# A change to a kernel

A Trainium2 kernel in raw Bass. Each change is traced through the code before it is run; then its result is given, and at the end why.

## The inputs

From the reference program:

~~~python
kernel_name = 'mk_prb_d2_jaxref_r8_fa9b73'
~~~

The reference program's inputs, by name, type and shape:

~~~text
L0_attn_x: float32 [4, 1024, 128]
L0_attn_Wqkv: float32 [128, 384]
L0_attn_bqkv: float32 [384]
L0_attn_Wout: float32 [128, 128]
L0_attn_bout: float32 [128]
L0_ffn_wqkv: float32 [24, 128]
L0_ffn_w1: float32 [8, 704, 128]
L0_ffn_w2: float32 [8, 128, 352]
L1_attn_W_in: float32 [128, 512]
L1_attn_conv_k: float32 [4, 128, 256]
L1_attn_conv_b: float32 [256]
L1_attn_W_x: float32 [256, 96]
L1_attn_W_dt: float32 [64, 256]
L1_attn_b_dt: float32 [256]
L1_attn_A_log: float32 [256, 16]
L1_attn_D: float32 [256]
L1_attn_W_out: float32 [256, 128]
L1_ffn_w_gate: float32 [352, 128]
L1_ffn_w_up: float32 [352, 128]
L1_ffn_w_down: float32 [128, 352]
~~~

## The kernel

This version passes the check below. Parts that the changes do not touch are left out, as marked.

~~~python
from contextlib import ExitStack
import numpy as np
import concourse.bass as bass
from concourse import mybir
F32 = mybir.dt.float32
BF16 = mybir.dt.bfloat16
I32 = mybir.dt.int32
U32 = mybir.dt.uint32
ALU = mybir.AluOpType
ACT = mybir.ActivationFunctionType
AX = mybir.AxisListType
P = 128
B, N = 4, 1024
TILES = N // P
HALF = N // 2
HEADS, DH = 16, 8
BAND = 64
NPAD = N + 2 * BAND
SETS = 4
HPS = HEADS // SETS
EXPERTS, F = 8, 352
CH = [(0, 128), (128, 128), (256, 96)]
DI, NST, DTR, TAPS = 256, 16, 64, 4
BLK = 16
NEG = -1.0e30
R_VALID = 9 * DH
R_MAX = R_VALID + 1
K_QK = R_VALID + 1
K_ALL = R_MAX + 3
def program(nc, x, Wqkv, bqkv, Wout, bout, wr, w1, w2, W_in, conv_k, conv_b, W_x, W_dt, b_dt, A_log, Dp, W_out,
            w_gate, w_up, w_down, out):
    parts_d = nc.dram_tensor("parts_d", [2, 3, P, N], BF16, kind="Internal").ap()
    maxp_d = nc.dram_tensor("maxp_d", [3 * HPS, N], BF16, kind="Internal").ap()
    b_d = nc.dram_tensor("b_d", [NST, N], F32, kind="Internal").ap()
    with ExitStack() as ctx:
        def sb(name, shape, dt=F32, where=ctx):
            return where.enter_context(nc.sbuf_tensor(name, shape, dt))
# ... lines 38 to 41 left out
        wqkv_s = sb("wqkv_s", [P, 3 * P])
# ... lines 43 to 46 left out
        wdx_s = sb("wdx_s", [P, 2, DI])
        wbc_in = sb("wbc_in", [P, 2, 3, 2 * NST])
        wo2_s = sb("wo2_s", [P, 2, P])
        wguT = sb("wguT", [P, 2 * F])
        wdT = sb("wdT", [P, 3, P])
        sel = sb("sel", [96, 2 * NST], BF16)
        ident = sb("ident", [P, P])
        identb = sb("identb", [P, P], BF16)
        minus = sb("minus", [P, P], BF16)
        minus_bc = sb("minus_bc", [96, 2, 96], BF16)
# ... lines 57 to 62 stand in the diff
        bo_b = sb("bo_b", [P, P])
        cb_s = sb("cb_s", [P, 2])
        bdt_s = sb("bdt_s", [P, 2])
        D_s = sb("D_s", [P, 2])
        A_s = sb("A_s", [P, 2, NST])
        iota8 = sb("iota8", [P, EXPERTS])
        eps_s = sb("eps_s", [P, 1])
        one_s = sb("one_s", [P, 1])
        x0 = sb("x0", [P, TILES, P])
        x1 = sb("x1", [P, TILES, P])
        xq = sb("xq", [P, TILES, P])
# ... lines 74 to 80 stand in the diff
        delta = sb("delta", [P, 2, N])
        du = sb("du", [P, 2, N])
        bcp = sb("bcp", [96, N], BF16)
        carry = sb("carry", [P, 2, NST])
        x_in = sb("x_in", [P, TILES, P])
        xn0 = sb("xn0", [P, TILES, P])
        stats = sb("stats", [P, TILES, 6])
        mv = [sb(f"mv{k}", [P, TILES, 2]) for k in range(2)]
        std = [sb(f"std{k}", [P, TILES]) for k in range(2)]
        rstd = [sb(f"rstd{k}", [P, TILES]) for k in range(2)]
# ... lines 91 to 99 left out
        with ExitStack() as sec:
            pt = [sb(f"pt{i}", [P, HPS, 2, P], F32, sec) for i in range(2)]
            negmax = sb("negmax", [P, TILES, HPS], F32, sec)
            nmr = sb("nmr", [P, TILES, HPS], F32, sec)
            nmp = sb("nmp", [P, TILES, 3, HPS], BF16, sec)
            nmT = sb("nmT", [3 * HPS, N], BF16, sec)
            turned = sb("turned", [P, HALF], F32, sec)
            rden = sb("rden", [P, HALF // 32], F32, sec)
            att = sb("att", [P, SETS, N], F32, sec)
# ... lines 109 to 116 left out
        with ExitStack() as sec:
            xn1 = sb("xn1", [P, TILES, P], F32, sec)
            xnT1 = sb("xnT1", [P, TAPS - 1 + N], F32, sec)
            bc = sb("bc", [96, N], F32, sec)
            bch = [sb(f"bch{i}", [96, N], BF16, sec) for i in range(2)]
            tqx = sb("tqx", [P, N], F32, sec)
            part = [sb(f"part{a}", [P, 3, N], BF16, sec) for a in range(2)]
# ... lines 124 to 151 left out
        ps = ctx.enter_context(nc.psum_tensor("ps", [P, 8, 512], F32))
        def bank(i, n=1):
            return ps[:, i:i + n, :].rearrange("p a b -> p (a b)")
        S = {name: sem(name) for name in SIGNALS}
# ... lines 156 to 160 left out
        def settle(eng):
            eng.sem_inc(S["settled"], 1)
        def barrier(eng, k):
            eng.sem_inc(S["section"], 1)
            eng.wait_ge(S["section"], 5 * k)
            settle(eng)
        def sections(eng, M, T, C):
# ... lines 168 to 183 left out
                M(j + 2, j + 1)
                barrier(eng, 9 + 3 * j)
            T(B - 1, B - 2, None)
            barrier(eng, 3 * B + 1)
            C(None, B - 1)
            barrier(eng, 3 * B + 2)
            M(None, B - 1)
            barrier(eng, 3 * B + 3)
            T(None, B - 1, None)
# ... lines 193 to 198 stand in the diff
            return y[g][:, :] if tb == 0 else du[:, g, 0:HALF]
        late_h = [xn0[:, 4 * g:4 * g + 4, :].rearrange("p i d -> p (i d)") for g in range(2)]
        def late_product(b0, n_, g):
            if n_ % 2 == 0:
                return delta[:, g, 0:HALF]
            if b0 is None:
                return pt[1][:, 2 * g:2 * g + 2, :, :].rearrange("p h j q -> p (h j q)")
            return xq[:, 4 * g:4 * g + 4, :].rearrange("p i d -> p (i d)")
        def late_output(n_, g):
# ... lines 208 to 227 left out
        def rounding(dve, chain, v, t):
            chain(dve.tensor_scalar(t.bitcast(I32), v.bitcast(I32), 0x7F800000, None, ALU.bitwise_and))
            chain(dve.tensor_scalar(t, t, 1.0, 1.5 * 2.0 ** 22, ALU.max, ALU.mult))
            chain(dve.scalar_tensor_tensor(out=v, in0=v, scalar=1.0 - 2.0 ** -24, in1=t, op0=ALU.mult, op1=ALU.add))
        def quantise(dve, chain, src, v, t, am, ri, n, least):
# ... lines 233 to 235 left out
            chain(dve.tensor_tensor(v3, src3, ri.unsqueeze(2).broadcast_to([P, n, BLK]), ALU.mult))
            rounding(dve, chain, v, t)
            chain(dve.tensor_tensor(v, v, t, ALU.subtract))
            chain(dve.tensor_tensor(v3, v3, am.unsqueeze(2).broadcast_to([P, n, BLK]), ALU.mult))
        @block.sync
        def _(sp):
# ... lines 242 to 244 left out
            def edge_rows():
                sp.wait_ge(S["rowset"], 3)
                sp.wait_ge(S["pad"], 2)
                for s in range(2):
                    k3 = ks[s]
                    sp.dma_start(qs[s][R_VALID:R_VALID + 1, :, :], ones_row[0:1, 0:N].unsqueeze(1).broadcast_to([1, HPS, N])).then_inc(S["rowdma"], 16)
                    sp.dma_start(k3[R_VALID:R_VALID + 1, :, :], rows[0:1, :].unsqueeze(1).broadcast_to([1, HPS, NPAD])).then_inc(S["rowdma"], 16)
                    for j in range(3):
                        sp.dma_start(k3[R_MAX + j:R_MAX + j + 1, :, :], ones_row[0:1, :].unsqueeze(1).broadcast_to([1, HPS, NPAD])).then_inc(S["rowdma"], 16)
# ... lines 254 to 266 left out
            def stack(a, s):
                for j in range(3):
                    src = parts_d[a, j, s * HPS * DH:(s + 1) * HPS * DH, :].rearrange("(h c) t -> c h t", c=DH)
                    for r in range(3):
                        row = (j * 3 + r if a == 0 else r * 3 + j) * DH
                        dst = qs[s % 2][row:row + DH, :, :] if a == 0 else ks[s % 2][row:row + DH, :, BAND:BAND + N]
                        sp.dma_start(dst, src).then_inc(S["stack_in"], 16)
            def load_b(b1, t, dst):
                tb, n_ = divmod(t, NST)
                w = b1 * 2 + tb
                for g in range(2):
                    sp.wait_ge(*product_made(w, n_ - RING, g))
                    settle(sp)
                sp.dma_start(dst, b_d[n_:n_ + 1, tb * HALF:(tb + 1) * HALF].broadcast_to([P, HALF]))\
# ... lines 281 to 286 left out
            def heads_out(b0):
                for a in range(2):
                    sp.wait_ge(S["hi_r"], b0 * 2 + a + 1)
                    settle(sp)
                    sp.wait_ge(S["mid_r"], b0 * 2 + a + 1)
                    settle(sp)
                    sp.wait_ge(S["lo_r"], b0 * 2 + a + 1)
                    settle(sp)
                    sp.dma_start(parts_d[a].rearrange("j p n -> p j n"), part[a][:, :, :]).then_inc(S["part_out"], 16)
                sp.wait_ge(S["part_out"], b0 * 32 + 32)
                settle(sp)
            def store_b(b1):
                sp.wait_ge(S["bc_r"], b1 * 2 + 1)
                settle(sp)
                sp.dma_start(b_d, bc[0:NST, :]).then_inc(S["b_out"], 16)
                sp.wait_ge(S["b_out"], b1 * 16 + 16)
                settle(sp)
                for t in range(RING):
                    load_b(b1, t, bs[t % RING][:, :])
            def M(b0, b1):
# ... lines 307 to 313 left out
                if b0 is not None:
                    sp.wait_ge(S["stack_in"], b0 * 16 * 72 + 16 * 36)
                    settle(sp)
            def T(b0, b1, ahead):
# ... lines 318 to 322 left out
                for s in range(SETS):
                    if b0 is not None:
                        v = b0 * SETS + s
                        sp.wait_ge(S["nmT_r"], nth("nmT_r", v))
                        settle(sp)
                        sp.dma_start(maxp_d, nmT[:, :]).then_inc(S["mp_out"], 16)
                        sp.wait_ge(S["mp_out"], v * 16 + 16 + 1)
                        settle(sp)
                        sp.dma_start(qs[s % 2][R_MAX:R_MAX + 3, :, :], maxp_d.rearrange("(j h) n -> j h n", j=3)).then_inc(S["mp_in"], 16)
                        sp.wait_ge(S["mp_in"], v * 16 + 16)
                        settle(sp)
                        if s == 1:
                            for s2 in range(2, 4):
                                sp.wait_ge(S["pv_p"], nth("pv_p", (b0 * SETS + s2 - 2) * TILES + TILES - 1))
                                settle(sp)
# ... lines 338 to 340 left out
                                settle(sp)
                            if b1 is not None:
                                sp.wait_ge(S["hqT_p"], nth("hqT_p", b1 * TILES + TILES - 1))
                                settle(sp)
                                for t in range(EARLY + 2, 2 * NST):
                                    load_b(b1, t, late_b(b0, t))
                if b1 is not None:
                    sp.wait_ge(S["fin_r"], b1 + 1)
                    settle(sp)
                    dst = out[b1:b1 + 1, :, :] if isinstance(b1, int) else out[bass.ds(b1, 1), :, :]
                    sp.dma_start(dst.rearrange("o (i p) d -> p (o i) d", p=P), x1[:, :, :]).then_inc(S["o_out"], 16)
                    if b0 is None:
                        sp.wait_ge(S["o_out"], b1 * 16 + 16)
                        settle(sp)
            sections(sp, M, T, C)
        @block.gpsimd
        def _(pool):
            n = 0
            def c(ins):
                nonlocal n
                n += 1
                ins.then_inc(S["cst"], 1)
                pool.wait_ge(S["cst"], n)
            c(pool.memset(ident[:, :], 0.0))
            c(pool.affine_select(out=ident[:, :], in_=ident[:, :], compare_op=ALU.not_equal, fill=1.0, base=0,
                                 pattern=[[-1, P]], channel_multiplier=1))
            c(pool.tensor_copy(identb[:, :], ident[:, :]))
            c(pool.memset(minus[:, :], 0.0))
            c(pool.affine_select(out=minus[:, :], in_=minus[:, :], compare_op=ALU.not_equal, fill=-1.0, base=0,
                                 pattern=[[-1, P]], channel_multiplier=1))
# ... lines 371 to 373 left out
                    c(pool.tensor_copy(minus_bc[r:r + 32, j, r:r + 32], minus[r:r + 32, r:r + 32]))
            c(pool.memset(mask_q[:, :], 0.0))
            c(pool.affine_select(out=mask_q[:, :], in_=mask_q[:, :], compare_op=ALU.is_ge, fill=NEG, base=0,
                                 pattern=[[1, 2 * P]], channel_multiplier=-1))
            c(pool.affine_select(out=mask_q[:, :], in_=mask_q[:, :], compare_op=ALU.is_ge, fill=NEG, base=2 * BAND,
                                 pattern=[[-1, 2 * P]], channel_multiplier=1))
            for r in (0, BAND):
                c(pool.tensor_copy(mask_h[r:r + BAND, :], mask_q[r:r + BAND, r:r + 3 * BAND]))
            c(pool.memset(mask_k[:, :], 0.0))
            c(pool.affine_select(out=mask_k[:, 0:P], in_=mask_k[:, 0:P], compare_op=ALU.is_ge, fill=NEG, base=0,
# ... lines 384 to 389 stand in the diff
            c(pool.iota(iota8[:, :], pattern=[[1, EXPERTS]], base=0, channel_multiplier=0, allow_small_or_imprecise_dtypes=True))
            c(pool.memset(sel[:, :], 0.0))
            for j in range(3):
                c(pool.affine_select(out=sel[:, :], in_=sel[:, :], compare_op=ALU.not_equal, fill=1.0, base=-32 * j,
                                     pattern=[[-1, 2 * NST]], channel_multiplier=1))
            c(pool.memset(wout_s[:, :, :], 0.0))
            c(pool.memset(xnT[:, :], 0.0))
            c(pool.memset(vaug[:, :, :, DH:DH + 1], 1.0))
            assert n == N_CST
            for s in range(2):
                pool.memset(ks[s][:, :, :], 0.0).then_inc(S["pad"], 1)
            pool.memset(rows[:, :], 0.0).then_inc(S["rowset"], 1)
            pool.memset(ones_row[:, :], 1.0).then_inc(S["rowset"], 1)
            pool.wait_ge(S["rowset"], 2)
            pool.memset(rows[:, 0:BAND], NEG)
            pool.memset(rows[:, BAND + N:NPAD], NEG).then_inc(S["rowset"], 1)
            for name, k in CREDIT.items():
                pool.sem_inc(S[name], k)
            def add(b0, b1, t, g):
                tb, n_ = divmod(t, NST)
                if b0 is None:
# ... lines 411 to 413 left out
                if n_ == 0:
                    pool.wait_ge(S["ud_r"], w * 2 + g + 1)
                else:
                    pool.wait_ge(S["y_r"], nth("y_r", 2 * (w * NST + n_ - 1) + g))
                o = sum_of(tb, g)
                pool.tensor_tensor(o, o, hc[g][n_ % 2][:, :] if t < EARLY else late_output(n_, g), ALU.add).then_inc(S["y_r"], 1)
                if n_ == NST - 1:
                    pool.wait_ge(S["y_r"], nth("y_r", 2 * (w * NST + n_) + g))
                    pool.tensor_tensor(u[:, g, tb * HALF:(tb + 1) * HALF], o, sres[:, g, tb * HALF:(tb + 1) * HALF], ALU.mult).then_inc(S["yg_r"], 1)
            def make(b0, b1, t, g):
                tb, n_ = divmod(t, NST)
                w = b1 * 2 + tb
                pool.wait_ge(S["b_in"][n_ % RING], 16 * (w * (NST // RING) + n_ // RING + 1))
                pool.wait_ge(S["h_s"], nth("h_s", 2 * (w * NST + n_ - 2) + g))
                pool.tensor_tensor(dBu[g][n_ % 2][:, :] if t < EARLY else late_product(b0, n_, g), du[:, g, tb * HALF:(tb + 1) * HALF],
                                   bs[n_ % RING][:, :] if t < EARLY else late_b(b0, t), ALU.mult).then_inc(S[("dBu0_r", "dBu1_r")[g]], 1)
            def C(b0, b1):
                if b1 is not None:
                    if not (isinstance(b1, int) and b1 == 0):
                        pool.wait_ge(S["o_out"], b1 * 16)
                        settle(pool)
                    pool.tensor_copy(x1[:, :, :], x0[:, :, :]).then_inc(S["x1_r"], 1)
                    pool.wait_ge(S["x1_r"], b1 + 1)
                    pool.wait_ge(S["u_r"], b1 * 4 + 2)
                    settle(pool)
                    pool.wait_ge(S["dl_r"], b1 * 2 + 1)
                    pool.tensor_tensor(du[:, :, 0:HALF], delta[:, :, 0:HALF], u[:, :, 0:HALF], ALU.mult).then_inc(S["du0_r"], 1)
                    pool.wait_ge(S["du0_r"], b1 + 1)
                    for g in range(2):
                        make(b0, b1, 0, g)
            def M(b0, b1):
                if b1 is None:
                    return
                for t in range(EARLY):
                    for g in range(2):
                        if t:
                            add(b0, b1, t - 1, g)
                        if t + 1 < EARLY:
                            make(b0, b1, t + 1, g)
                for g in range(2):
                    add(b0, b1, EARLY - 1, g)
# ... lines 455 to 457 left out
            def T(b0, b1, ahead):
# ... lines 459 to 463 left out
                def each(v):
                    return v.unsqueeze(2).broadcast_to([P, 2 * F // BLK, BLK])
# ... lines 466 to 479 left out
                if b0 is not None:
# ... lines 481 to 484 left out
                    both(add, EARLY)
                    back(0)
                    back(1)
                    both(add, EARLY + 1)
# ... lines 489 to 492 left out
                    for t in range(EARLY + 2, 2 * NST):
                        for g in range(2):
                            add(b0, b1, t, g)
# ... lines 496 to 508 left out
        def _(act):
# ... lines 510 to 519 left out
            for dst, src in (
                (wqkv_s[:, :], Wqkv), (win_x[:, :], W_in[:, 0:DI]), (wg_s[:, :], W_in[:, DI:2 * DI]), (conv_s[:, :, :], conv_k.rearrange("t i o -> i t o")),
# ... lines 522 to 524 left out
                (bv_b[:, :], bqkv[2 * P:3 * P].unsqueeze(0).broadcast_to([P, P])),
                (bo_b[:, :], bout.unsqueeze(0).broadcast_to([P, P])),
# ... lines 527 to 532 left out
            act.wait_ge(S["cst"], N_CST)
            for h in range(HPS):
                act.dma_start(wout_s[32 * h:32 * h + DH, :, :], Wout.rearrange("(s h c) n -> h c s n", h=HPS, c=DH)[h]).then_inc(S["w_in"], 16)
# ... lines 536 to 566 left out
            act.activation(A_s[:, :, :], al_s[:, :, :], ACT.Exp).then_inc(S["a_neg"], 1)
# ... lines 568 to 581 left out
            def C(b0, b1):
# ... lines 583 to 589 left out
                def dt_exp(h):
                    act.wait_ge(S["z_r"], b1 * 4 + 2 * h + 2)
                    act.activation(delta[:, :, h * HALF:(h + 1) * HALF], delta[:, :, h * HALF:(h + 1) * HALF], ACT.Exp).then_inc(S["ex_r"], 1)
# ... lines 593 to 602 left out
                if b0 is not None:
                    for h in range(2):
                        act.wait_ge(S["xnT_p"], b0 * 2 + h + 1)
                        act.copy(xnT[:, BAND + h * HALF:BAND + (h + 1) * HALF], bank(h)).then_inc(S["xnT_r"], 1)
# ... lines 607 to 614 left out
                if b0 is not None:
                    head_part(0, 1)
                    act.wait_ge(S["rexp_i"], b0 + 1)
                    act.activation(pr[:, :, :, :], pr[:, :, :, :], ACT.Exp).then_inc(S["rexp_o"], 1)
# ... lines 619 to 636 left out
                if b0 is not None:
                    act.wait_ge(S["two_i"], b0 + 1)
                    act.activation(pw[0][:, :], pw[0][:, :], ACT.Exp).then_inc(S["two_o"], 1)
# ... lines 640 to 651 left out
            def M(b0, b1):
                def decay(t, g):
# ... lines 654 to 658 left out
                    act.activation(decay_bank(g), delta[:, g, tb * HALF:(tb + 1) * HALF], ACT.Exp,
                                   scale=A_s[:, g, n_:n_ + 1]).then_inc(S["dA_r"], 1)
# ... lines 661 to 665 left out
                def through(tb):
                    for g in range(2):
                        if tb:
                            act.wait_ge(*product_made(b1 * 2, NST - 1, g))
                        act.mul(sum_of(tb, g), u[:, g, tb * HALF:(tb + 1) * HALF], D_s[:, g:g + 1]).then_inc(S["ud_r"], 1)
# ... lines 671 to 681 left out
                        keep(t, 1)
                        if t == NST - 1 and b0 is not None and b1 is not None:
                            through(1)
            def T(b0, b1, ahead):
                def minus_max(s):
                    v = b0 * SETS + s
                    act.wait_ge(S["nmT_p"], nth("nmT_p", v))
                    act.wait_ge(S["mp_out"], v * 16 + 1)
                    act.copy(nmT[:, :], bank(5).bitcast(BF16)[0:3 * HPS, :]).then_inc(S["nmT_r"], 1)
                def probs(s, i, par):
# ... lines 692 to 698 stand in the diff
                    n_ = t % NST
                    w = (b1 * 2 + 1) * NST + n_
                    act.wait_ge(S["h_s"], nth("h_s", 2 * w + g - 1))
                    act.activation(late_banks(b0)[0], delta[:, g, HALF:N], ACT.Exp, scale=A_s[:, g, n_:n_ + 1]).then_inc(S["dA_r"], 1)
                def first_pass(s):
                    if b1 is None:
                        return
                    for i in range(TILES):
                        j, f = i % 2, b1 * TILES + i
                        if b0 is None and s == 0 and i < 6:
                            late_decay(EARLY + i // 2, i % 2)
                        if s == 0:
# ... lines 711 to 715 left out
                            act.activation(tg[j][:, :], bank((6, 4)[j])[:, 0:F], ACT.Tanh, scale=0.5).then_inc(S["tg_r"], 1)
# ... lines 717 to 759 left out
        def _(pe):
            pe.wait_ge(S["cst"], N_CST)
# ... lines 762 to 805 left out
            def up(b0, k, gate):
# ... lines 807 to 815 left out
                pe.matmul(bank((2, 6)[k % 2] if gate else k % 2)[0:m, :], w1T[:, k // 3, gate * F + f0:gate * F + f0 + m],
                          xnT[:, BAND + tb * HALF:BAND + (tb + 1) * HALF], start=True, stop=True).then_inc(S["g_p" if gate else "a_p"], 1)
            def C(b0, b1):
# ... lines 819 to 839 left out
                def bc_less(j):
                    pe.wait_ge(S["bh_r"], b1 * 2 + j + 1)
                    for h in range(2):
                        t = pe.matmul(bank(h)[0:96, :], minus_bc[:, j, :], bch[j][:, h * HALF:(h + 1) * HALF],
                                      start=False, stop=True, skip_group_check=True)
                    t.then_inc(S["bc_p"], 1)
                def to_heads(a):
                    for h in range(2):
                        t = pe.matmul(bank(6 + h), wqkv_s[:, a * P:(a + 1) * P], xnT[:, BAND + h * HALF:BAND + (h + 1) * HALF],
                                      start=True, stop=True)
                    t.then_inc(S["qk_p"], 1)
                def heads_less(a, j):
                    pe.wait_ge(S[("hi_r", "mid_r")[j]], b0 * 2 + a + 1)
                    for h in range(2):
                        t = pe.matmul(bank(6 + h), minus[:, :], part[a][:, j, h * HALF:(h + 1) * HALF], start=False, stop=True, skip_group_check=True)
                    t.then_inc(S["qk_m"], 1)
                if b0 is not None:
                    turn(0, b0, "xnT_p")
                    pe.wait_ge(S["xnT_r"], b0 * 2 + 2)
# ... lines 859 to 868 stand in the diff
                    turn(1, b1, "xnT1_p")
                if b0 is not None:
# ... lines 871 to 877 stand in the diff
                    conv(0, 0)
                if b0 is not None:
                    heads_less(0, 1)
                if b1 is not None:
                    conv(1, 0)
                if b0 is not None:
                    pe.wait_ge(S["lo_r"], b0 * 2 + 1)
                    to_heads(1)
                if b1 is not None:
                    pe.wait_ge(S["xnT1_r"], b1 * 2 + 2)
                    conv(0, 1)
                if b0 is not None:
# ... lines 890 to 896 stand in the diff
                if b1 is not None:
                    conv(1, 1)
                    dt(1)
                    b_and_c()
                    pe.wait_ge(S["z_r"], b1 * 4 + 2)
                    gates(0)
                    bc_less(0)
                    if b0 is not None:
                        pe.wait_ge(S["lo_r"], b0 * 2 + 2)
                    gates(1)
# ... lines 907 to 910 left out
            def spread_c(b1, t, o):
# ... lines 912 to 914 left out
                pe.matmul(o, sel[:, NST + n_:NST + n_ + 1].broadcast_to([96, P]),
                          bcp[:, tb * HALF:(tb + 1) * HALF], start=True, stop=True).then_inc(S["cc_p"], 1)
            def add(b0, b1, t):
# ... lines 918 to 925 left out
            def M(b0, b1):
# ... lines 927 to 940 left out
                for e in range(2 * EXPERTS):
                    ts = steps(e) if b1 is not None else ()
                    up(b0, 3 * e, 1)
                    if len(ts) > 0:
                        spread_c(b1, ts[0], bank(4))
                        add(b0, b1, ts[0] - 1)
# ... lines 947 to 951 left out
                    if len(ts) > 1:
                        spread_c(b1, ts[1], bank(4))
                        add(b0, b1, ts[1] - 1)
# ... lines 955 to 960 left out
                if b1 is not None:
                    add(b0, b1, EARLY - 1)
                    if b0 is None:
                        pe.wait_ge(S["y_r"], nth("y_r", 2 * (b1 * 2 * NST + EARLY) - 1))
                for s in range(4):
                    down(2 * EXPERTS - 1, s)
            def T(b0, b1, ahead):
                def scores_q(s, i):
                    if b0 is None:
                        return
                    pe.wait_ge(S["max_r"], nth("max_r", (b0 * SETS + s) * TILES + i - 2))
                    for h in range(HPS):
# ... lines 973 to 979 stand in the diff
                                      skip_group_check=True)
                    t.then_inc(S["s1_p"], 1)
                def gate_turn(i):
                    f = b1 * TILES + i
                    pe.wait_ge(S["xqT_r"], nth("xqT_r", f - 2))
                    pe.transpose(bank(5)[:, (i % 2) * P:(i % 2 + 1) * P], xq[:, i, :], ident[:, :]).then_inc(S["xqT_p"], 1)
                def gate(i):
                    f = b1 * TILES + i
                    pe.wait_ge(S["xqT_r"], nth("xqT_r", f))
# ... lines 989 to 1013 left out
                def late_down():
# ... lines 1015 to 1020 left out
                    t.then_inc(S["ld_p"], 1)
                def first_pass(s):
                    if s >= 2 and b0 is not None:
                        pe.wait_ge(S["stack_in"], b0 * 16 * 72 + 16 * 18 * (s + 1))
                        pe.wait_ge(S["p_r"], nth("p_r", (b0 * SETS + 1) * TILES + TILES - 1))
# ... lines 1026 to 1030 left out
                    for i in range(TILES):
# ... lines 1032 to 1039 left out
                        if b0 is None and i % 2 == 0:
                            spread_c(b1, EARLY + i // 2, late_banks(b0)[1])
                            if i:
                                add(b0, b1, EARLY + i // 2 - 1)
# ... lines 1044 to 1047 left out
                def turn_max(s):
# ... lines 1049 to 1053 left out
                        pe.wait_ge(S[name], nth(name, b1 * TILES + TILES - 1))
                    pe.wait_ge(S["nmT_r"], nth("nmT_r", v - 1))
                    pe.wait_ge(S["nm_lo"], v + 1)
                    for i in range(TILES):
                        t = pe.transpose(bank(5).bitcast(BF16)[0:3 * HPS, i * P:(i + 1) * P],
                                         nmp[:, i, :, :].rearrange("p j h -> p (j h)"), identb[:, :])
                    t.then_inc(S["nmT_p"], 1)
                def second_pass(s):
                    if b0 is None:
                        return
# ... lines 1064 to 1075 stand in the diff
                        if i % 4 == 0:
                            if s % 2 == 0:
                                pe.wait_ge(S["nmT_r"], nth("nmT_r", b0 * SETS + s + 1))
# ... lines 1079 to 1088 stand in the diff
                    if b1 is not None and s == 0:
                        pe.wait_ge(S["hb_r"], nth("hb_r", b1 * TILES + TILES - 1))
                    if b1 is not None and s == 2:
                        pe.wait_ge(S["hqT_r"], nth("hqT_r", b1 * TILES + TILES - 1))
                        pe.wait_ge(S["res_r"], nth("res_r", b1 * TILES + TILES - 1))
                    late = {(0, 0): 0, (1, 0): 1, (2, 0): 2, (2, 4): 3, (3, 0): 4, (3, 4): 5}
                    scores_k(0)
                    for i in range(TILES):
                        if b1 is not None and (s, i) in late:
                            spread_c(b1, EARLY + late[s, i], late_banks(b0)[1])
# ... lines 1099 to 1103 left out
                if b0 is None:
                    first_pass(0)
                    for t in range(EARLY + 4, 2 * NST):
                        spread_c(b1, t, late_banks(b0)[1])
                        add(b0, b1, t - 1)
                    add(b0, b1, 2 * NST - 1)
# ... lines 1110 to 1134 left out
        def _(dve):
# ... lines 1136 to 1148 left out
            def spread_of(k, src, at, link):
# ... lines 1150 to 1152 left out
                settle(dve)
# ... lines 1154 to 1185 left out
            def C(b0, b1):
                link0, n0 = chain("link0", None if b0 is None else b0 * N_LINK0)
                link1, n1 = chain("link1", None if b1 is None else b1 * N_LINK1)
                def least_z(h):
                    dve.wait_ge(S["dt_p"], b1 * 2 + h + 1)
                    for g in range(2):
                        dve.tensor_scalar(delta[:, g, h * HALF:(h + 1) * HALF], bank(4 - 2 * h + g), bdt_s[:, g:g + 1], 20.0, ALU.add, ALU.min)\
                            .then_inc(S["z_r"], 1)
                bv3 = bv_b[:, :].rearrange("p (h c) -> p h c", h=HEADS).unsqueeze(1)
# ... lines 1195 to 1197 left out
                    dve.memset(xnT1[:, 0:TAPS - 1], 0.0).then_inc(S["xs_pad"], 1)
                if b0 is not None:
                    dve.wait_ge(S["rt_p"], b0 + 1)
                    dve.tensor_copy(rt[:, :, :], bank(2)[:, 0:TILES * 24].rearrange("p (i c) -> p i c", i=TILES)).then_inc(S["rt_r"], 1)
                    dve.wait_ge(S["rt_r"], b0 + 1)
                    sh = [P, TILES, EXPERTS, EXPERTS]
                    rq = rt[:, :, 0:8].unsqueeze(3).broadcast_to(sh)
                    rk = rt[:, :, 8:16].unsqueeze(2).broadcast_to(sh)
                    rv = rt[:, :, 16:24].unsqueeze(2).broadcast_to(sh)
                    mx, num, dn = r64
# ... lines 1208 to 1217 stand in the diff
                    if b1 is not None:
                        dve.wait_ge(S["x1_r"], b1 + 1)
                        dve.wait_ge(S["xn1_r"], b1 * 2 + 2)
                    dve.tensor_tensor(x0[:, :, :], x_in[:, :, :], bo_b[:, :].unsqueeze(1).broadcast_to([P, TILES, P]), ALU.add)\
                        .then_inc(S["x0_in"], 1)
                    dve.wait_ge(S["rexp_o"], b0 + 1)
                    link0(dve.tensor_reduce(dn[:, :, :], pr[:, :, :, :], AX.X, ALU.add))
                    link0(dve.tensor_tensor(pr[:, :, :, :], pr[:, :, :, :], rv, ALU.mult))
                    link0(dve.tensor_reduce(num[:, :, :], pr[:, :, :, :], AX.X, ALU.add))
                    link0(dve.reciprocal(dn[:, :, :], dn[:, :, :]))
                    link0(dve.tensor_tensor(num[:, :, :], num[:, :, :], dn[:, :, :], ALU.mult))
                    settle(dve)
# ... lines 1230 to 1232 left out
                    settle(dve)
# ... lines 1234 to 1245 left out
                if b0 is not None:
                    dve.wait_ge(S["two_o"], b0 + 1)
                    link0(dve.tensor_scalar(pw[1][:, :], pw[0][:, :], 1.0, None, ALU.add))
# ... lines 1249 to 1251 left out
                    io = iota8[:, :].unsqueeze(1).broadcast_to(s3)
                    link0(dve.tensor_tensor(score[:, :, :], io, topf[:, :, 0:1].broadcast_to(s3), ALU.is_equal))
                    link0(dve.tensor_tensor(eqs[:, :, :], io, topf[:, :, 1:2].broadcast_to(s3), ALU.is_equal))
                    link0(dve.tensor_tensor(score[:, :, :], score[:, :, :], pw[1][:, :].unsqueeze(2).broadcast_to(s3), ALU.mult))
                    link0(dve.tensor_tensor(eqs[:, :, :], eqs[:, :, :], pw[2][:, :].unsqueeze(2).broadcast_to(s3), ALU.mult))
                    link0(dve.tensor_tensor(score[:, :, :], score[:, :, :], eqs[:, :, :], ALU.add))
                if b1 is not None:
# ... lines 1259 to 1261 left out
                    dve.tensor_copy(bch[1][:, :], bank(0, 2)[0:96, :]).then_inc(S["bh_r"], 1)
                    for h in range(2):
                        dh = delta[:, :, h * HALF:(h + 1) * HALF]
                        dve.wait_ge(S["sp_r"], b1 * 2 + h + 1)
                        dve.tensor_scalar(dh, dh, 0.001, 0.1, ALU.max, ALU.min).then_inc(S["dl_r"], 1)
                        if h == 0:
                            dve.wait_ge(S["bc_p"], b1 * 3 + 3)
                            dve.tensor_copy(bcp[:, :], bank(0, 2)[0:96, :]).then_inc(S["bc_r"], 1)
                    dve.wait_ge(S["dl_r"], b1 * 2 + 2)
# ... lines 1271 to 1277 stand in the diff
                    dve.wait_ge(S["bc_r"], b1 * 2 + 2)
                    assert n1[0] == N_LINK1, n1
            def finish(b1, tb):
                w = b1 * 2 + tb
                dve.wait_ge(S["y_r"], nth("y_r", 2 * (w + 1) * NST - 1))
                for g in range(2):
                    uh = u[:, g, tb * HALF:(tb + 1) * HALF]
                    dve.scalar_tensor_tensor(out=uh, in0=uh, scalar=D_s[:, g:g + 1], in1=bank(2 * tb + g),
                                             op0=ALU.mult, op1=ALU.add).then_inc(S["yy_r"], 1)
                    dve.wait_ge(S["yy_r"], tb * 2 + g + 1)
                    dve.tensor_tensor(uh, uh, sres[:, g, tb * HALF:(tb + 1) * HALF], ALU.mult).then_inc(S["yg_r"], 1)
            def M(b0, b1):
# ... lines 1290 to 1300 left out
                def gather(e):
# ... lines 1302 to 1307 left out
                    for s in range(4):
                        xa = x0[:, tb * 4 + s, :]
                        t = dve.scalar_tensor_tensor(out=xa, in0=out_bank(tb, e)[:, s * P:(s + 1) * P],
                                                     scalar=score[:, tb * 4 + s, e:e + 1], in1=xa, op0=ALU.mult, op1=ALU.add)
                    t.then_inc(S["o_r"], 1)
                def scan(t, g):
# ... lines 1314 to 1321 left out
                    dve.tensor_tensor_scan(hs[g][n_ % 2][:, :], decay_bank(g), dBu[g][n_ % 2][:, :], carry[:, g, n_:n_ + 1] if tb else 0.0,
                                           ALU.mult, ALU.add).then_inc(S["h_s"], 1)
# ... lines 1324 to 1370 left out
            def T(b0, b1, ahead):
                def maxima(s, i):
# ... lines 1373 to 1375 left out
                    dve.tensor_reduce(negmax[:, i, :], bank(2 * (i % 2), 2).rearrange("p (h k) -> p h k", h=HPS)[:, :, 0:3 * BAND], AX.X, ALU.max,
                                      negate=True).then_inc(S["max_r"], 1)
                def gated(i):
                    f = b1 * TILES + i
                    dve.wait_ge(S["tg_r"], f + 1)
                    dve.scalar_tensor_tensor(out=tg[i % 2][:, :], in0=tg[i % 2][:, :], scalar=1.0, in1=bank((6, 4)[i % 2])[:, 0:F],
                                             op0=ALU.add, op1=ALU.mult).then_inc(S["tgg_r"], 1)
# ... lines 1383 to 1397 left out
                def result(i):
                    dve.wait_ge(S["dn_p"], nth("dn_p", b1 * TILES + i))
                    dve.tensor_tensor(x1[:, i, :], x1[:, i, :], bank(6 + i % 2)[:, 0:P], ALU.add).then_inc(S["res_r"], 1)
                def late_result():
                    dve.wait_ge(S["ld_p"], b1 + 1)
                    dve.wait_ge(S["res_r"], nth("res_r", b1 * TILES + TILES - 1))
                    xa = x1[:, 4:8, :]
                    dve.tensor_tensor(xa, xa, bank(6).rearrange("p (i d) -> p i d", i=4), ALU.add).then_inc(S["fin_r"], 1)
                def late_scan(k, g):
# ... lines 1407 to 1413 left out
                    dve.tensor_tensor_scan(late_h[g], late_banks(b0)[0], late_product(b0, n_, g), carry[:, g, n_:n_ + 1],
                                           ALU.mult, ALU.add).then_inc(S["h_s"], 1)
# ... lines 1416 to 1465 left out
                def share(s, half):
# ... lines 1467 to 1472 left out
                    link(dve.reciprocal(rden[:, :], turned[:, :].rearrange("p (b c) -> p b c", c=32)[:, :, DH]))
                    link(dve.transpose(turned[:, :].rearrange("p (b c) -> p b c", c=32),
                                       rden[:, :].unsqueeze(2).broadcast_to([P, HALF // 32, 32])))
# ... lines 1476 to 1503 left out
                def second_passes_2():
                    late_scan(2, 0)
                    if ahead is not None:
                        dve.wait_ge(S["x_in"], ahead * 16 + 16)
                        settle(dve)
# ... lines 1509 to 1537 left out
                if ahead is not None:
                    ahead_normalise(ahead)
                if b0 is not None:
                    for h in range(2):
                        dve.wait_ge(S["wo_p"], b0 * 2 + h + 1)
                        xa = x0[:, 4 * h:4 * h + 4, :]
                        dve.tensor_tensor(xa, xa, bank(h).rearrange("p (i d) -> p i d", i=4), ALU.add).then_inc(S["x0_r"], 1)
                        if h == 0 and b1 is not None:
                            late_result()
                    dve.wait_ge(S["x0_r"], b0 * 2 + 2)
# ... lines 1548 to 1554 stand in the diff
N_LINK1 = 11
CREDIT = {"pv_p": 2, "p_r": 2, "max_r": 2, "att_r": 2, "o_c": 2, "nmT_p": 1, "nmT_r": 1, "mp_out": 1, "xqT_r": 2, "gu_p": 2, "tgg_r": 2, "q_done": 2, "hb_r": 2,
          "hqT_r": 2, "dn_p": 2, "res_r": 2, "sa_r": 2, "h_r": 4, "o_r": 1, "hc_r": 4, "y_r": 4,
          "yg_r": 2, "dBu0_r": 4, "dBu1_r": 4, "h_s": 4}
SIGNALS = (
    "std0_r", "std1_r", "xn0_r", "xn1_r", "link0", "link1", "dBu0_r", "dBu1_r", "ln0", "ln1", "q_scale",
    "q_round", "den_r", "g_p", "a_p", "cc_p", "settled", "section", "h_s", "st_tr", "rowset",
    "pad", "rowdma", "stack_in", "x_in", "hi_r", "mid_r", "lo_r", "b_out", "part_out", "nmT_r", "mp_out", "mp_in", "pv_p",
    "res_r", "o_out", "cst", "x1_r", "hc_r", "yy_r", "y_r", "q_over", "q_done", "w_in", "a_neg",
    "st_cp", "wg_t", "wg_c", "xnT1_p", "xnT1_r", "xnT_p", "xnT_r", "conv_p", "u_r", "qk_p",
    "rexp_i", "rexp_o", "mg_t", "mg_c", "mg_p", "link2", "bc_p", "bc_r", "bh_r", "ex_r", "z_r", "gate_p", "gate_r", "qk_m", "two_i", "two_o", "sp_r", "h_r", "sa_r", "dA_r",
    "nmT_p", "s2_p", "p_r", "xqT_p", "gu_p", "xqT_r", "gt_p", "hb_r", "tg_r", "hqT_p", "dn_p", "hqT_r", "o_c",
    "q_w", "xs_pad", "rt_p", "v_p", "rt_r", "v_r", "dt_p", "o_r", "o_p", "max_r", "s1_p", "tgg_r", "nm_lo",
    "att_r", "wo_p", "stz", "wg_in", "x0_in", "dl_r", "du_r", "carry_r", "yg_r", "nm_hi", "nm_rest", "nm_mid", "x0_r",
    "fin_r", "ld_p", "ud_r", "du0_r",
)
_INS = ['L0_attn_x', 'L0_attn_Wqkv', 'L0_attn_bqkv', 'L0_attn_Wout', 'L0_attn_bout', 'L0_ffn_wqkv', 'L0_ffn_w1', 'L0_ffn_w2',
        'L1_attn_W_in', 'L1_attn_conv_k', 'L1_attn_conv_b', 'L1_attn_W_x', 'L1_attn_W_dt', 'L1_attn_b_dt', 'L1_attn_A_log',
        'L1_attn_D', 'L1_attn_W_out', 'L1_ffn_w_gate', 'L1_ffn_w_up', 'L1_ffn_w_down']
def kernel(**inputs):
    import concourse.bacc as bacc
    from concourse.bass_utils import run_bass_kernel_spmd
    nc = bacc.Bacc("TRN2", target_bir_lowering=False, num_devices=1)
    arrays, args = {}, []
    for name in _INS:
        a = np.ascontiguousarray(inputs[name])
        arrays[f"in_{name}"] = a
        args.append(nc.dram_tensor(f"in_{name}", a.shape, mybir.dt.from_np(a.dtype), kind="ExternalInput").ap())
    args.append(nc.dram_tensor("out_0", (B, N, P), F32, kind="ExternalOutput").ap())
    program(nc, *args)
    r = run_bass_kernel_spmd(nc, [arrays], core_ids=[0])
    return r.results[0]["out_0"]
~~~

## The check

Each version is built for the chip and then run in the instruction-level simulator with its race detector on. The run must end, and the outputs must be finite and agree with the reference within bounds. A version can fail by a data race, a semaphore race, a deadlock, NaN or inf, wrong values, a read of memory that it has not written, or a refusal by the build. The simulator fills memory that was never written with NaN and refuses most reads of bytes that still belong to an earlier tile.

## Change 1, to the kernel above

~~~diff
--- before.py
+++ after.py
@@ -57,6 +57,7 @@
         mask_q = sb("mask_q", [P, 2 * P], BF16)
         mask_h = sb("mask_h", [P, 3 * BAND], BF16)
         mask_k = sb("mask_k", [P, 2 * P], BF16)
+        mask_c = sb("mask_c", [P, 3 * BAND], BF16)
         zerob = sb("zerob", [P, P], BF16)
         bqk = sb("bqk", [P, 2])
         bv_b = sb("bv_b", [P, P])
@@ -74,7 +75,7 @@
         xnT = sb("xnT", [P, NPAD])
         qs = [sb(f"qs{s}", [P, HPS, N], BF16) for s in range(2)]
         ks = [sb(f"ks{s}", [P, HPS, NPAD], BF16) for s in range(2)]
-        vaug = sb("vaug", [P, TILES + 1, HEADS, DH + 1])
+        vaug = sb("vaug", [P, TILES, HEADS, DH + 1])
         score = sb("score", [P, TILES, EXPERTS])
         sres = sb("sres", [P, 2, N])
         u = sb("u", [P, 2, N])
@@ -193,6 +194,8 @@
             barrier(eng, 3 * B + 4)
         def rounder(b0, k):
             return tq[:, :] if b0 is not None or k % 2 == 0 else pt[0][:, :, :, :].rearrange("p h j q -> p (h j q)")[:, 0:2 * F]
+        def probs_of(i):
+            return pt[i % 2][:, :, :, :].rearrange("p h j q -> p (h j q)")[:, 0:3 * HPS * BAND].rearrange("p (h k) -> p h k", h=HPS)
         def decay_bank(g):
             return bank((5, 7)[g])
         def sum_of(tb, g):
@@ -384,6 +387,13 @@
                                  pattern=[[-1, P]], channel_multiplier=1))
             c(pool.affine_select(out=mask_k[:, P:2 * P], in_=mask_k[:, P:2 * P], compare_op=ALU.is_ge, fill=NEG, base=0,
                                  pattern=[[1, P]], channel_multiplier=-1))
+            c(pool.memset(mask_c[:, 0:P], 0.0))
+            c(pool.affine_select(out=mask_c[:, 0:P], in_=mask_c[:, 0:P], compare_op=ALU.is_ge, fill=NEG, base=BAND,
+                                 pattern=[[1, P]], channel_multiplier=-1))
+            c(pool.affine_select(out=mask_c[:, 0:P], in_=mask_c[:, 0:P], compare_op=ALU.is_ge, fill=NEG, base=BAND,
+                                 pattern=[[-1, P]], channel_multiplier=1))
+            c(pool.tensor_copy(mask_c[0:BAND, P:P + BAND], mask_k[0:BAND, P:P + BAND]))
+            c(pool.tensor_copy(mask_c[BAND:P, P:P + BAND], mask_k[BAND:P, BAND:P]))
             c(pool.memset(zerob[:, :], 0.0))
             c(pool.memset(eps_s[:, :], 1e-5))
             c(pool.memset(one_s[:, :], 1.0))
@@ -692,7 +702,7 @@
                     w = (b0 * SETS + s) * TILES + i
                     act.wait_ge(S["s2_p"], w + 1)
                     act.wait_ge(S["pv_p"], nth("pv_p", w - 2))
-                    act.activation(pt[par][:, :, :, :], bank(2 * par, 2), ACT.Exp, scale=float(DH) ** -0.5).then_inc(S["p_r"], 1)
+                    act.activation(probs_of(par), bank(2 * par, 2).rearrange("p (h k) -> p h k", h=HPS)[:, :, 0:3 * BAND], ACT.Exp, scale=float(DH) ** -0.5).then_inc(S["p_r"], 1)
                 def late_decay(t, g):
                     if b1 is None:
                         return
@@ -859,10 +869,9 @@
                     for i in range(TILES):
                         t = pe.matmul(bank(2)[:, i * 24:(i + 1) * 24], xnT[:, BAND + i * P:BAND + (i + 1) * P], wrT[:, :], start=True, stop=True)
                     t.then_inc(S["rt_p"], 1)
-                    pe.matmul(bank(3)[:, 0:P], xnT[:, N:N + P], wqkv_s[:, 2 * P:3 * P], start=True, stop=True).then_inc(S["v_p"], 1)
                     to_heads(0)
                     for j in range(TILES):
-                        t = pe.matmul(bank(4 + j // 4)[:, (j % 4) * P:(j % 4 + 1) * P], xnT[:, j * P:(j + 1) * P], wqkv_s[:, 2 * P:3 * P],
+                        t = pe.matmul(bank(4 + j // 4)[:, (j % 4) * P:(j % 4 + 1) * P], xnT[:, BAND + j * P:BAND + (j + 1) * P], wqkv_s[:, 2 * P:3 * P],
                                       start=True, stop=True)
                     t.then_inc(S["v_p"], 1)
                 if b1 is not None:
@@ -871,7 +880,6 @@
                     heads_less(0, 0)
                     if b1 is not None:
                         pe.wait_ge(S["rt_r"], b0 + 1)
-                        pe.wait_ge(S["v_r"], b0 * 3 + 1)
                 if b1 is not None:
                     pe.wait_ge(S["xs_pad"], b1 + 1)
                     pe.wait_ge(S["xnT1_r"], b1 * 2 + 1)
@@ -890,7 +898,7 @@
                     heads_less(1, 0)
                 if b1 is not None:
                     if b0 is not None:
-                        pe.wait_ge(S["v_r"], b0 * 3 + 3)
+                        pe.wait_ge(S["v_r"], b0 * 2 + 2)
                     dt(0)
                 if b0 is not None:
                     heads_less(1, 1)
@@ -973,7 +981,8 @@
                         o = bank(2 * (i % 2) + h // 2)[:, (h % 2) * 256:(h % 2) * 256 + 3 * BAND]
                         for r in (0, BAND):
                             pe.matmul(o[r:r + BAND, :], qs[s % 2][0:K_QK, h, i * P + r:i * P + r + BAND],
-                                      ks[s % 2][0:K_QK, h, i * P + r:i * P + r + 3 * BAND], start=True, stop=False, skip_group_check=True)
+                                      ks[s % 2][0:K_QK, h, i * P + r:i * P + r + 3 * BAND], start=(h % 2 == 0), stop=False,
+                                      skip_group_check=True)
                     for k in range(2):
                         o = bank(2 * (i % 2) + k).rearrange("p (h k) -> p h k", h=2)[:, :, 0:3 * BAND]
                         t = pe.matmul(o, identb[:, :], mask_h[:, :].unsqueeze(1).broadcast_to([P, 2, 3 * BAND]), start=False, stop=True,
@@ -1064,12 +1073,18 @@
                     base = (b0 * SETS + s) * TILES
                     def scores_k(i):
                         pe.wait_ge(S["p_r"], nth("p_r", base + i - 2))
-                        for h in range(HPS):
-                            o = bank(2 * (i % 2) + h // 2)[:, (h % 2) * 256:(h % 2) * 256 + 256]
-                            q = qs[s % 2][0:K_ALL, h, i * P:(i + 1) * P]
-                            pe.matmul(o, identb[:, :], mask_k[:, :], start=True, stop=False)
-                            for j in range(2):
-                                t = pe.matmul(o[:, j * P:(j + 1) * P], ks[s % 2][0:K_ALL, h, (i + j) * P:(i + j + 1) * P], q, start=False, stop=(j == 1))
+                        q, k = qs[s % 2], ks[s % 2]
+                        for n in range(2):
+                            o = bank(2 * (i % 2) + n).rearrange("p (h k) -> p h k", h=2)
+                            pe.matmul(o[:, :, 0:3 * BAND], identb[:, :], mask_c[:, :].unsqueeze(1).broadcast_to([P, 2, 3 * BAND]), start=True,
+                                      stop=False, skip_group_check=True)
+                            for h in range(2):
+                                pe.matmul(o[:, h, 0:P], k[0:K_ALL, 2 * n + h, i * P + BAND:i * P + BAND + P], q[0:K_ALL, 2 * n + h, i * P:(i + 1) * P],
+                                          start=False, stop=True, skip_group_check=True)
+                            for h in range(2):
+                                for r, kc, qc in ((0, P + BAND, BAND), (BAND, 0, 0)):
+                                    t = pe.matmul(o[r:r + BAND, h, P:P + BAND], k[0:K_ALL, 2 * n + h, i * P + kc:i * P + kc + BAND],
+                                                  q[0:K_ALL, 2 * n + h, i * P + qc:i * P + qc + BAND], start=False, stop=True, skip_group_check=True)
                         t.then_inc(S["s2_p"], 1)
                     def values(i):
                         o = bank(4 + i // 4)
@@ -1079,10 +1094,14 @@
                             pe.wait_ge(S["o_c"], nth("o_c", (b0 * SETS + s) * 2 + i // 4 - 2))
                             pe.matmul(o, identb[:, :], zerob[:, :].unsqueeze(1).broadcast_to([P, 4, P]), start=True, stop=True, skip_group_check=True)
                         pe.wait_ge(S["p_r"], nth("p_r", base + i))
-                        for j in range(2):
-                            for h in range(HPS):
-                                t = pe.matmul(o[32 * h:32 * h + DH + 1, (i % 4) * P:(i % 4 + 1) * P], vaug[:, i + j, s * HPS + h, :],
-                                              pt[i % 2][:, h, j, :], start=False, stop=(j == 1), skip_group_check=True)
+                        c0 = (i % 4) * P
+                        for h in range(HPS):
+                            t = pe.matmul(o[32 * h:32 * h + DH + 1, c0:c0 + P], vaug[:, i, s * HPS + h, :], probs_of(i)[:, h, 0:P],
+                                          start=False, stop=True, skip_group_check=True)
+                        for r, to, qc in ((0, i + 1, BAND), (BAND, i - 1, 0)):
+                            for h in range(HPS if 0 <= to < TILES else 0):
+                                t = pe.matmul(o[32 * h:32 * h + DH + 1, c0 + qc:c0 + qc + BAND], vaug[r:r + BAND, to, s * HPS + h, :],
+                                              probs_of(i)[r:r + BAND, h, P:P + BAND], start=False, stop=True, skip_group_check=True)
                         t.then_inc(S["pv_p"], 1)
                     pe.wait_ge(S["mp_in"], (b0 * SETS + s + 1) * 16)
                     pe.wait_ge(S["max_r"], nth("max_r", (b0 * SETS + s // 2 * 2 + 1) * TILES + TILES - 1))
@@ -1208,10 +1227,7 @@
                     link0(dve.tensor_tensor(pr[:, :, :, :], rq, rk, ALU.mult))
                     link0(dve.tensor_reduce(mx[:, :, :], pr[:, :, :, :], AX.X, ALU.max))
                     dve.tensor_tensor(pr[:, :, :, :], pr[:, :, :, :], mx[:, :, :].unsqueeze(3).broadcast_to(sh), ALU.subtract).then_inc(S["rexp_i"], 1)
-                    dve.wait_ge(S["v_p"], b0 * 2 + 1)
-                    dve.tensor_tensor(vaug[:, TILES:TILES + 1, :, 0:DH], bank(3)[:, 0:P].rearrange("p (j h c) -> p j h c", j=1, h=HEADS),
-                                      bv3, ALU.add).then_inc(S["v_r"], 1)
-                    dve.wait_ge(S["v_p"], b0 * 2 + 2)
+                    dve.wait_ge(S["v_p"], b0 + 1)
                     for k in range(2):
                         dve.tensor_tensor(vaug[:, 4 * k:4 * k + 4, :, 0:DH], bank(4 + k).rearrange("p (j h c) -> p j h c", j=4, h=HEADS),
                                           bv3.broadcast_to([P, 4, HEADS, DH]), ALU.add).then_inc(S["v_r"], 1)
@@ -1271,7 +1287,7 @@
                     dve.tensor_tensor(du[:, :, HALF:N], delta[:, :, HALF:N], u[:, :, HALF:N], ALU.mult).then_inc(S["du_r"], 1)
                 if b0 is not None:
                     dve.wait_ge(S["x0_in"], b0 + 1)
-                    dve.wait_ge(S["v_r"], b0 * 3 + 3)
+                    dve.wait_ge(S["v_r"], b0 * 2 + 2)
                     assert n0[0] == N_LINK0, n0
                 if b1 is not None:
                     dve.wait_ge(S["du_r"], b1 + 1)
@@ -1548,7 +1564,7 @@
             sections(dve, M, T, C)
 N_W = 22
 STAGES = 6
-N_CST = 28
+N_CST = 33
 RING = 4
 EARLY = 26
 N_LINK0 = 18
~~~

### Trace

1. Hunks in order.
- `mask_c` [P, 192] BF16 is added, 384 B per partition.
- `vaug` drops from 9 to 8 tiles, 16·9·4 = 576 B less.
- `probs_of(i)` views the first 768 of the 1024 fp32 of `pt[i % 2]` as [P, 4, 192].
- Five Pool constants fill `mask_c`.
- ACT's exp reads banks 2·par and 2·par+1, columns 0:192 of each 256.
- PE in `C`: the bank 3 V matmul goes, and the other eight read `xnT` from BAND + j·P.
- PE's `v_r` wait for b0·3+1 goes; the wait before `dt(0)` becomes b0·2+2.
- First-pass scores: `start=(h % 2 == 0)`.
- `scores_k`: mask first, then a centre block and two 64×64 edge blocks per head, banks 2·(i%2)+n.
- `values`: a centre matmul and edge matmuls on half partitions, bank 4+i//4.
- DVE: the ninth V add goes; `v_p` b0+1, `v_r` b0·2+2.
- `N_CST` goes from 28 to 33.

2. Constants. The added `c(...)` calls are one memset, two affine_selects and two copies: 5, and 28+5 = 33, so `assert n == N_CST` holds. The copies follow both `mask_k` selects, and `c` waits after each call. `mask_c[0:64, 128:192]` and `mask_c[64:128, 128:192]` fill the third block; columns 0:128 come from the memset. All 192 columns are written before PE passes `pe.wait_ge(S["cst"], N_CST)`. Source and destination partitions agree, both in SBUF, legal for Pool. SBUF shrinks by 192 B net.

3. Centre mask. The selects keep 64+c−p ≥ 0 and 64−c+p ≥ 0, so |c−p| ≤ 64. The centre block uses padded keys i·P+64+p, real key i·P+p, against query i·P+c. That is the band.

4. Edge masks. For r=0 the padded key is i·P+192+p, real i·P+128+p, and the query is i·P+64+c. The difference is 64+p−c, so c ≥ p is needed. `mask_k[0:64, 128:192]` comes from a select keeping c−p ≥ 0. For r=64 the real key is i·P−64+p' and the query i·P+c, difference −64+p'−c, so p' ≥ c is needed. `mask_k[64:128, 64:128]` keeps p−c ≥ 0, which is p' ≥ c there. Both match. Queries 64..127 reach keys up to 191 and queries 0..63 reach down to −64, so nothing in the band is lost or counted twice.

5. Bounds. At i=7, r=0 the key columns are 1088:1152, and NPAD is 1152. At i=0, r=64 they are 0:64, the padding: `rows` gives NEG through row `R_VALID`, zero elsewhere by the `ks` memset. Those scores go to exp as about −1e30 and give 0, finite.

6. Written bits in `scores_k`. The mask matmul has `start=True` over 128 partitions and 2·192 columns. It clears the bank's bits and sets those of columns 0:192 and 256:448. The centre writes o[:, h, 0:128] and the edges o[r:r+64, h, 128:192], all `start=False`, so each adds onto the mask. Head 2n+h lies in bank 2·(i%2)+n, so ACT's view with h=4 sees heads 0..3 in order. Shapes: lhsT [76,128] with rhs [76,128], and [76,64] with [76,64]. ACT reads [P,4,192] and writes [P,4,192]; no column outside the written ones is read.

7. First pass: can h=1 with `start=False` add to old data? At h=0, r=0 clears quadrants 0 and 1 and r=64 clears quadrants 2 and 3, for the whole 2 KiB bank, as the Trainium skill (PSUM) states. At h=1 the bits of columns 256:448 are clear, so it overwrites. The mask matmul then adds to both heads. Formerly h=1's `start=True` cleared head 0's bits, and the mask replaced head 0's scores. That would only have given a weaker maximum, to which softmax is indifferent. The new flags are the sound ones.

8. `values`, bits and operands. For i=0 and 4 the zero matmul covers the bank with `start=True`; later writes accumulate. i=0: centre; r=0 uses `vaug[0:64, 1]` for queries 64..127; r=64 has to=−1 and is skipped. i=3: edges from `vaug[0:64, 4]` and `vaug[64:128, 2]`. i=7: to=8 is skipped, then `vaug[64:128, 6]`. The probability partitions equal the key partitions in each case. `t` is always the last matmul, so one `pv_p` per tile. Operands are both fp32, both starting at 0 or both at 64, outputs at 32·h; legal starts.

9. Row tiles: are r=0 (rows 0..63) and r=64 (rows 64..127) into one bank a conflict? The Trainium skill (PSUM) says different row tiles must not write one bank at the same time. Between r=0,h=0 and r=64,h=0 stand three matmuls in other quadrants, and matmuls start and complete in program order, but nothing printed forbids overlap on the array. For i=1..6 both edges run. No printed line closes this for silicon. Under the stated check, the two are writes of one engine on one queue, whose PSUM writes land in issue order. Whether the detector reports row tiles is not shown; it stays the open risk.

10. Buffer reuse. ACT's write of `pt[i%2]` waits on `pv_p` of w−2, and `values(i)` increments after its last read of the buffer. `scores_k(i)` waits on `p_r` base+i−2 before reusing its banks. The edge reads touch `probs_of(i)` only, covered by `p_r` base+i.

11. V in `C`. j=7 reads `xnT` columns 960:1088, the end of the written range, after `xnT_r` b0·2+2. V tile j now holds keys j·P..j·P+127, matching step 8. The memset of `vaug[:, :, :, DH:DH+1]` still supplies the denominator ones in eight tiles. No printed read of tile 8 remains.

12. `v_p` and `v_r`. PE increments `v_p` once per batch, so DVE's b0+1 is 1,2,3,4. DVE increments `v_r` twice, so b0·2+2 is 2,4,6,8 in the closing DVE wait and 4,6,8 in the PE wait before `dt(0)`. No stale multiple of 3 is printed.

13. The removed PE wait guarded DVE's read of bank 3 by the extra V add. Both writer and reader are gone. Bank 2 keeps its guard `rt_r`, and banks 4 and 5 keep `v_r` before `dt(0)`. The `conv` lines are left out; the printed removals leave no bank 3 reader from V.

14. Weighing. Masks, bits, counts and indices all agree. The riskiest new access is the pair of half-partition edge matmuls into bank 4+i//4. Their sums are ordered by PE's in-order writes and the `start=True` zero matmul; only the row-tile rule remains against them. A pass is expected, with a PSUM conflict as the likeliest alternative.

Verdict before the run: it passes the check (chance of passing: 80 in 100).

### Result

The version failed with a data race.

~~~text
PsumBankConflict: PSUM bank conflict (core 0): PE WRITE(ps) and the earlier PE WRITE(ps) both use PSUM bank 4, partitions 0-31, and nothing orders them: the earlier instruction is PE instruction #646 and engine PE is only synchronized with PE instructions through #618. PSUM collision: two Tensor Engine matmuls from different row tiles (stationary operands at SBUF partitions 0 and 64, tiling mode 64x32) write the same PSUM bank quadrant (partitions 0-8 and 0-8) without ordering. The PE array runs different row tiles of one tiling mode concurrently; on trn2 this is NRT error 1004 (PSUM_COLLISION) at 4 or more fp32 columns per matmul and silently wrong sums at 1-2 columns.
Prior Instruction I-6253 :  PE Matmult out=[dt.float32@ps_set+2240:[[4096, 9], [1, 64]]] in=[dt.float32@pt1_set+128:[[1024, 64], [1, 64]], dt.float32@vaug_set+288:[[1152, 64], [1, 9]]] start_tensor_calc=False stop_tensor_calc=True tile_size=(64, 32) tile_position=(0, 0) 
Current Instruction I-6257 :  PE Matmult out=[dt.float32@ps_set+2176:[[4096, 9], [1, 64]]] in=[dt.float32@pt1_set+65664:[[1024, 64], [1, 64]], dt.float32@vaug_set+73728:[[1152, 64], [1, 9]]] start_tensor_calc=False stop_tensor_calc=True tile_size=(64, 32) tile_position=(64, 0) 
~~~

## Trying a fix

Step 9 found it: #646 is tile 1's r=0, h=0 edge and the current instruction its r=64 partner, both in bank 4, while PE is synchronized only through #618. Completion waits must separate the row tiles, within a tile and between successive tiles sharing a bank.

~~~diff
--- before.py
+++ after.py
@@ -1096,8 +1096,13 @@
                         pe.wait_ge(S["p_r"], nth("p_r", base + i))
                         c0 = (i % 4) * P
+                        if i:
+                            pe.wait_ge(S["pv_p"], nth("pv_p", base + i - 1))
                         for h in range(HPS):
                             t = pe.matmul(o[32 * h:32 * h + DH + 1, c0:c0 + P], vaug[:, i, s * HPS + h, :], probs_of(i)[:, h, 0:P],
                                           start=False, stop=True, skip_group_check=True)
                         for r, to, qc in ((0, i + 1, BAND), (BAND, i - 1, 0)):
+                            if r and i:
+                                t.then_inc(S["ev_p"], 1)
+                                pe.wait_ge(S["ev_p"], (b0 * SETS + s) * (TILES - 1) + i)
                             for h in range(HPS if 0 <= to < TILES else 0):
                                 t = pe.matmul(o[32 * h:32 * h + DH + 1, c0 + qc:c0 + qc + BAND], vaug[r:r + BAND, to, s * HPS + h, :],
@@ -1583,5 +1588,5 @@
     "q_w", "xs_pad", "rt_p", "v_p", "rt_r", "v_r", "dt_p", "o_r", "o_p", "max_r", "s1_p", "tgg_r", "nm_lo",
     "att_r", "wo_p", "stz", "wg_in", "x0_in", "dl_r", "du_r", "carry_r", "yg_r", "nm_hi", "nm_rest", "nm_mid", "x0_r",
-    "fin_r", "ld_p", "ud_r", "du0_r",
+    "fin_r", "ld_p", "ud_r", "du0_r", "ev_p",
 )
 _INS = ['L0_attn_x', 'L0_attn_Wqkv', 'L0_attn_bqkv', 'L0_attn_Wout', 'L0_attn_bout', 'L0_ffn_wqkv', 'L0_ffn_w1', 'L0_ffn_w2',
~~~

The `ev_p` wait puts every r=64 group after the completed r=0 group or, at i=7, after the centre; the `pv_p` wait puts the next tile after r=64. `ev_p` rises seven times per set, matching TILES-1, and `pv_p` keeps one increment per tile. PE waits only on work it has already issued, so no cycle arises. The risk is one more semaphore, or a later fault that this error hid. Chance of passing: 83 in 100.

The patched version passed the check.

The run confirms that both waits together clear the conflict and that no later fault shows in the check (not run on a chip). The patch cures the fault and keeps the change whole, giving up overlap on the array between the edge passes. The `pv_p` wait exceeds the need at i=1, where tile 0 has no r=64 group, at i=4, where the bank changes, and at i=7, where r=0 is skipped; at i=7 the `ev_p` wait has no r=0 group to wait for either. That the `pv_p` count names tile i−1 rests on `nth`, whose lines are left out. Neither wait was tested alone.

## Why change 1 failed

Different row tiles of one tiling mode must not write one PSUM bank × quadrant at the same time, as the Trainium skill's PSUM page says. Disjoint columns do not help, and neither does queue order; a completion wait separates them. A chip is open to the same error (not run). Before the change every matmul into these banks from `values` contracted all 128 rows from partition 0, the zero matmul through `identb` and the others through `vaug[:, i + j, ...]`, so `values` had no second row tile.

The trace in hindsight. Step 9 found the exact pair and its three intervening matmuls, then set it aside as an open risk: "Under the stated check, the two are writes of one engine on one queue, whose PSUM writes land in issue order." Issue order was taken as enough for the check, although the same step had granted that nothing forbids overlap on the array. The array runs row tiles of one tiling mode concurrently, although matmuls start and complete in program order. Three matmuls do not make a wait.

Step 9 also looked only inside one tile. Where both exist, the r=64 group of one tile and the r=0 group of the next write the same bank too, except from i=3 to i=4, and the patched version orders these with `pv_p`.

Step 8's "legal starts" tested alignment alone, and step 14 repeated step 9's ordering claim, so the forecast ranked a certain conflict at i=1 below a pass.

Step 5 is also wrong in "zero elsewhere": `edge_rows` writes `ones_row` across all NPAD columns of rows R_MAX to R_MAX+2. The rows of `qs` from R_MAX to R_MAX+2, which carry the maximum's parts, are therefore added in the padding too. The NEG row still dominates, so its conclusion stands.

To carry over. When a change splits a matmul's contraction into parts that start at different partitions, compare the row tiles (operand start partitions) of nearby matmuls that write one PSUM bank and quadrant, in the next loop trip as well. Disjoint columns, and program order on TensorE, do not separate two row tiles of one tiling mode; a completion wait, or another bank or quadrant, does.
